# A change to a kernel

A Trainium2 kernel in raw Bass. Each change is traced through the code before it is run; then its result is given, and at the end why.

## The inputs

The reference program's inputs, by name, type and shape:

~~~text
x: float32 [4, 512, 128]
ctx_1024: float32 [4, 77, 128]
L0_xattn_Wq: float32 [128, 128]
L0_xattn_bq: float32 [128]
L0_xattn_Wk: float32 [128, 128]
L0_xattn_bk: float32 [128]
L0_xattn_Wv: float32 [128, 128]
L0_xattn_bv: float32 [128]
L0_xattn_Wo: float32 [128, 128]
L0_xattn_bo: float32 [128]
L0_ffn_w_router: float32 [8, 128]
L0_ffn_Wg: float32 [8, 256, 128]
L0_ffn_Wu: float32 [8, 256, 128]
L0_ffn_Wd: float32 [8, 128, 256]
L0_ffn_sg: float32 [256, 128]
L0_ffn_su: float32 [256, 128]
L0_ffn_sd: float32 [128, 256]
L1_attn_W_qkv: float32 [384, 128]
L1_xattn_ln_media_w: float32 [128]
L1_xattn_ln_media_b: float32 [128]
L1_xattn_ln_lat_w: float32 [128]
L1_xattn_ln_lat_b: float32 [128]
L1_xattn_Wq: float32 [128, 1024]
L1_xattn_bq: float32 [1024]
L1_xattn_Wkv: float32 [128, 2048]
L1_xattn_bkv: float32 [2048]
L1_xattn_Wout: float32 [1024, 128]
L1_xattn_bout: float32 [128]
L1_ffn_cn_w1: float32 [128, 128]
L1_ffn_cn_b1: float32 [128]
L1_ffn_cn_w2: float32 [128, 64]
L1_ffn_cn_b2: float32 [64]
L1_ffn_cn_w3: float32 [64, 32]
L1_ffn_cn_b3: float32 [32]
L1_ffn_cn_w4: float32 [32, 1]
L1_ffn_cn_b4: float32 [1]
L1_ffn_gc_w1: float32 [128, 64]
L1_ffn_gc_b1: float32 [64]
L1_ffn_gc_w2: float32 [64, 32]
L1_ffn_gc_b2: float32 [32]
L1_ffn_gc_w3: float32 [32, 1]
L1_ffn_gc_b3: float32 [1]
L1_ffn_adaptive_range: float32 [1]
~~~

## The kernel

This version passes the check below. Parts that the changes do not touch are left out, as marked.

~~~python
from contextlib import ExitStack
import concourse.bass as bass
from concourse import mybir
F32 = mybir.dt.float32
F32R = mybir.dt.float32r
U32 = mybir.dt.uint32
ACT = mybir.ActivationFunctionType
ALU = mybir.AluOpType
AX = mybir.AxisListType
P = 128
B, S, D = 4, 512, 128
NT = S // P
TILES = B * NT
CK = 77
NH = 16
DH = D // NH
DW = 64
INNER = NH * DW
NHP = NH // 2
PAIRS = B * NHP
KEYS = S + CK
KEYS_PAD = KEYS + 1
KB = (KEYS + P - 1) // P
# ... lines 24 to 33 left out
SCALE_W = DW ** -0.5
# ... lines 35 to 66 left out
def lane_a_tasks():
# ... lines 68 to 71 left out
        for kind, b in between0(tt):
# ... lines 73 to 76 left out
    t += [("qT", 0), ("qT", 1), ("xT", "D", B - 1)] + [("qkv", B - 1, i) for i in range(NT)] + [("qT", 2), ("latT", 0), ("qT", 3)]
    t += [("latT", b) for b in range(1, B)]
# ... lines 79 to 93 left out
        for kind, b in between0(tt):
# ... lines 95 to 102 left out
    for kind, b in (("kv", 0), ("kv", 1), ("oD", 0), ("kv", 2), ("oD", 1), ("oD", 2), ("kv", 3), ("oD", 3)):
# ... lines 104 to 111 left out
LA, LV = lane_a_tasks(), lane_v_tasks()
SLOTS = 2 * KB
STEPS = PAIRS
MAX_UNITS = {0: [0], 1: [1, 2], 2: [3, 4], 3: [5, 6], 4: [7], 5: [8, 9]}
def step_tasks(p):
    t = {}
    if p + 2 < PAIRS:
        t[0], t[3], t[5] = [("Q", p + 2)], [("K", p + 2)], [("Kt", p + 2)]
    if p + 1 < PAIRS:
        t[6] = [("c", p + 1)]
    b, hp = divmod(p, NHP)
# ... lines 123 to 132 stand in the diff
    return ([(key, 1) for key in tasks.get(slot - 1, []) if key[0] in ("Q", "K")] + now
            + [(key, 1) for key, _ in now if key[0] == "Kt"])
PROLOGUE = ([("norm", 0), ("Q", 0), ("K", 0), ("Kt", 0), ("latT", 1), ("norm", 1), ("norm", 2), ("V", 0, 0), ("V", 0, 1),
# ... lines 136 to 142 stand in the diff
        for slot in range(SLOTS):
            t += step_tasks(p).get(slot, [])
    return {key: n for n, key in enumerate(t + EPILOGUE)}
PJ = proj_tasks()
def decoder(nc, x, ctx, wq0, bq0, wk0, bk0, wv0, bv0, wo0, bo0, w_router, w_g, w_u, w_d, s_g, s_u, s_d, w_qkv,
            med_w, med_b, lat_w, lat_b, wq1, bq1, wkv1, bkv1, wout1, bout1,
            cw1, cb1_, cw2, cb2_, cw3, cb3_, cw4, cb4_, gw1, gb1, gw2, gb2, gw3, gb3, arange, out):
    es = ExitStack()
    with es:
        def sb(name, shape, dt=F32):
            return es.enter_context(nc.sbuf_tensor(name, shape, dt))
        def sem(name):
            return es.enter_context(nc.semaphore(name))
# ... lines 156 to 160 left out
        XT = sb("XT", [P, B, S])
        Y = sb("Y", [P, B, NT, D])
        big_at = nc.sbuf_base
        BIG = sb("BIG", [P, 6656])
# ... lines 165 to 169 left out
        MEDT = sb("MEDT", [P, B, KEYS_PAD - S])
# ... lines 171 to 174 left out
        ident = sb("ident", [P, P])
# ... lines 176 to 178 left out
        hmask = sb("hmask", [P, NH])
        hmask_s = sb("hmask_s", [P, NH])
# ... lines 181 to 203 left out
        v0x = sb("v0x", [CK, B, NH, DH + 1])
        mx0 = sb("mx0", [P, 2, NH])
        r0 = sb("r0", [P, 2, NH])
# ... lines 207 to 219 left out
        cA, cB = sb("cA", [P, 1]), sb("cB", [P, B])
        cbias = sb("cbias", [P, 2])
        QA = [[sb(f"QA{r}{h}", [P, S], F32R) for h in range(2)] for r in range(3)]
        KA = [[sb(f"KA{r}{h}", [P, KEYS_PAD], F32R) for h in range(2)] for r in range(3)]
        QB = [[sb(f"QB{r}{h}", [P, S], F32R) for h in range(2)] for r in range(3)]
        KBt = [[sb(f"KB{r}{h}", [P, KEYS_PAD], F32R) for h in range(2)] for r in range(3)]
        mxm = sb("mxm", [P, 2, 2, NT])
# ... lines 227 to 233 stand in the diff
        vflat = VXA[:].rearrange("p a j h d -> p (a j h d)")
        up_weights = vflat[:, 0:2 * NW].rearrange("p (a k d) -> p a k d", a=2, d=P)
        wgT, wuT, wdT = (vflat[:, NW * n:NW * n + NW].rearrange("p (k d) -> p k d", d=P) for n in range(3))
        def over(name, at, shape):
            return nc.alloc_sbuf_tensor_at(name, shape, F32R, offset=at)
        UPHI = over("UPHI", reg_at, [P, 2, EXPERTS * HB, P])
        UPLO = over("UPLO", vxa_at, [P, 2, EXPERTS * HB, P])
        XHI = over("XHI", reg_at + 4 * (6400 - 2 * S), [P, 2, S])
        XLO = over("XLO", xt_at, [P, B, S])
        WQHI, WQLO = over("WQHI", big_at + 4 * 5184, [P, INNER]), over("WQLO", wq1_at, [P, INNER])
        MEDHI, MEDLO = over("MEDHI", big_at + 4 * 6208, [P, B, KEYS_PAD - S]), over("MEDLO", medt_at, [P, B, KEYS_PAD - S])
        WKVHI, WKVLO = over("WKVHI", big_at + 4 * 3072, [P, 2 * INNER]), over("WKVLO", reg_at + 4 * (6400 - 2 * INNER), [P, 2 * INNER])
        LATHI, LATLO = over("LATHI", x_odd_at, [P, B, S]), over("LATLO", xt_at, [P, B, S])
        DG = Y[:].rearrange("p b t d -> p b (t d)")
        RBv = BIG[:, 0:2048].rearrange("p (b n) -> p b n", b=B)
        EX = BIG[:, 2048:6144].rearrange("p (r t n) -> p r t n", r=2, t=NT)
        GX = REG[:, 0:1024].rearrange("p (r n) -> p r n", r=2)
        SM = BIG[:, 0:2 * NH * CK].rearrange("p (r n) -> p r n", r=2)
        PT0 = BIG[0:CK, 2560:2560 + 2 * NH * P].rearrange("p (r h n) -> p r h n", r=2, h=NH)
        QT0 = vflat[:, 3 * NW:3 * NW + 2048].rearrange("p (b n) -> p b n", b=B)
        ctxT, k0T = (vflat[:, 3 * NW + n:3 * NW + n + B * CK].rearrange("p (b k) -> p b k", b=B) for n in (2048, 2048 + B * CK))
        ctxn = vflat[0:CK, 3 * NW + 2048 + 2 * B * CK:3 * NW + 2048 + 2 * B * CK + B * D].rearrange("p (b d) -> p b d", b=B)
        KBD = REG[:, 0:B * NH * CK].rearrange("p (b h k) -> p b h k", b=B, h=NH)
        bv1b = BIG[:, 5120:5120 + NHP * P].rearrange("p (c n) -> p c n", c=NHP)
        C0, C0T = Y, XT
        SG = BIG[:, 0:2048].rearrange("p (r n) -> p r n", r=4)
        HX = BIG[:, 2048:5120].rearrange("p (r k n) -> p r k n", r=3, k=HB)
        QD = X_EVEN[:].rearrange("p (b t) n -> p b t n", b=B)
        KD = Y
        VXv = vflat[:, 3 * NW:3 * NW + B * NT * (D + 1)].rearrange("p (b t n) -> p b t n", b=B, t=NT)
        SQ = vflat[:, 3 * NW + B * NT * (D + 1):3 * NW + B * NT * (D + 1) + 2 * NT * D].rearrange("p (a t n) -> p a t n", a=2, t=NT)
        NSQ = 2 * NT * NH
        sums_at = 3 * NW + B * NT * (D + 1) + 2 * NT * D
        SSQ = [vflat[:, sums_at + NSQ * b:sums_at + NSQ * b + NSQ] for b in range(B - 1)] + [BIG[:, 6520:6520 + NSQ]]
        KVB = BIG[:, 4096:4096 + B * (D + NH)].rearrange("p (b n) -> p b n", b=B)
# ... lines 269 to 275 stand in the diff
        H1 = BIG[:, 0:2048].rearrange("p (b n) -> p b n", b=B)
        H2 = BIG[:, 2048:4096].rearrange("p (b n) -> p b n", b=B)
        H3 = BIG[:, 4096:6144].rearrange("p (b n) -> p b n", b=B)
        TH = REG[:, 0:2048].rearrange("p (b n) -> p b n", b=B)
        CP = REG[:, 2048:4096].rearrange("p (b n) -> p b n", b=B)
        PS = es.enter_context(nc.psum_tensor("PS", [P, 8, 512], F32))
        def bank_a(n):
            return PS[:, 4 + n % 2, :]
        def bank_v(n):
            return PS[:, 6 + n % 2, :]
# ... lines 286 to 302 left out
        pj_full, pj_free, hi_ready = (sem(n) for n in ("pj_full", "pj_free", "hi_ready"))
        mu_full, mu_free, cm_ready = (sem(n) for n in ("mu_full", "mu_free", "cm_ready"))
        c_in = [sem(f"c_in{r}") for r in range(3)]
        sw_ready, pw_ready, pv_ready, on_ready = (sem(n) for n in ("sw_ready", "pw_ready", "pv_ready", "on_ready"))
# ... lines 307 to 318 left out
        def _(sp):
# ... lines 320 to 339 left out
            sp.dma_start(b1s[:, 1, :], bkv1[:, 0:NHP]).then_inc(perc_in, 16)
            sp.dma_start(b1s[:, 2, :], bkv1[:, NHP:2 * NHP]).then_inc(perc_in, 16)
# ... lines 342 to 356 left out
            for p in range(PAIRS):
                r = p % 3
                sp.wait_ge(pj_free, PJ["c", p] + 1)
                for h in range(2):
                    row = DW * (1 - h)
# ... lines 362 to 368 left out
        def _(pool):
            pool.memset(ident[:], 0.0).then_inc(consts, 1)
# ... lines 371 to 381 left out
            pool.affine_select(out=ident[:], in_=ident[:], compare_op=ALU.not_equal, fill=1.0, base=0,
                               pattern=[[-1, P]], channel_multiplier=1).then_inc(consts, 1)
            pool.affine_select(out=hmask[:], in_=hmask[:], compare_op=ALU.is_ge, fill=0.0, base=0,
                               pattern=[[-DH, NH]], channel_multiplier=1).then_inc(consts, 1)
            pool.wait_ge(consts, 14)
            pool.affine_select(out=hmask[:], in_=hmask[:], compare_op=ALU.is_ge, fill=0.0, base=DH - 1,
                               pattern=[[DH, NH]], channel_multiplier=-1).then_inc(consts, 1)
# ... lines 389 to 393 left out
            def settled(ins):
                setup[0] += 1
                ins.then_inc(setup_done, 1)
                pool.wait_ge(setup_done, setup[0])
            def last_layers():
                pool.wait_ge(cn_in, N_CN)
                settled(pool.tensor_copy(cn4[0:32, :], w4col[:, 0:1].broadcast_to([32, P])))
                settled(pool.tensor_copy(gn3[:], w4col[:, 1:2].broadcast_to([32, P])))
# ... lines 402 to 410 left out
            settled(pool.tensor_copy(bv0b[:], b0s[:, 2:3].broadcast_to([P, P])))
            for r in range(3):
                for h in range(2):
                    lo = DW * (1 - h)
                    settled(pool.memset(QB[r][h][lo:lo + DW, :].bitcast(F32), 0.0))
                    settled(pool.memset(KBt[r][h][lo:lo + DW, :].bitcast(F32), 0.0))
            for r in range(3):
                for h in range(2):
                    lo = DW * (1 - h)
                    settled(pool.memset(KBt[r][h][lo:lo + 1, :].bitcast(F32), 1.0))
# ... lines 421 to 424 left out
            for b in range(1, B):
                pool.tensor_tensor(KBD[:, b], k0T[:, b, :].unsqueeze(1).broadcast_to([P, NH, CK]),
                                   hmask[:].unsqueeze(2).broadcast_to([P, NH, CK]), ALU.mult).then_inc(kbd_more, 1)
            pool.wait_ge(v_free, LV["cb0",] + 1)
            def residual0(b):
                pool.wait_ge(a_full, LA["xT", "B", b] + 1)
                pool.tensor_tensor(xtile("A", b), xtile("A", b), CB0[:].unsqueeze(1).broadcast_to([P, NT, D]), ALU.add).then_inc(xr_ready, 1)
# ... lines 432 to 437 left out
            def split_w(e):
                pool.wait_ge(uphi_ready, e + 1)
                blocks = slice(HB * e, HB * e + HB)
# ... lines 441 to 459 left out
            def invert(b):
                pool.wait_ge(ssq_ready, b + 1)
                pool.tensor_tensor(SSQ[b], SSQ[b], half_neg[:, 0:1].broadcast_to([P, NSQ]), ALU.pow).then_inc(pow_ready, 1)
# ... lines 463 to 470 left out
                    for n in range(3):
                        split_wide(n)
            for key in D_NORMS:
                if key == ("D", 3):
                    split_lat(0)
                    split_wide(3)
                    split_wide(4)
# ... lines 478 to 484 stand in the diff
                    split_lat(1)
            for b in range(2, B):
                split_lat(b)
            pool.wait_ge(v_free, LV["cb1",] + 1)
            for b in range(B):
                pool.wait_ge(x_ready, LN["lat", b] + 1)
                pool.tensor_tensor(xtile("D", b), xtile("D", b), CB1[:].unsqueeze(1).broadcast_to([P, NT, D]), ALU.add).then_inc(xr_ready, 1)
            last_layers()
            for p in range(STEPS):
                if p % NHP == 1 and p > 1:
                    rstd(("E", p // NHP - 1))
# ... lines 496 to 499 left out
        def _(act):
# ... lines 501 to 508 left out
            for b in range(B):
                act.wait_ge(x_in[b], 16)
                for t in range(NT):
                    tt = NT * b + t
                    act.activation(BIG[:, 2048 + 128 * tt:2048 + 128 * tt + 128], XS["0"][:, tt, :], ACT.Square,
# ... lines 514 to 542 left out
            for tt in range(TILES):
# ... lines 544 to 549 left out
                for kind, b in between0(tt):
                    if kind == "cT":
                        evac(("cT", b), C0T[:, b, :])
                    elif kind == "x":
                        input0(b)
                    elif kind == "q":
                        queries0(b)
                    elif kind == "media":
# ... lines 558 to 562 left out
                    elif kind == "xC":
# ... lines 564 to 570 left out
            for e in range(EXPERTS):
                blocks = slice(HB * e, HB * e + HB)
# ... lines 573 to 590 left out
            for n in range(B * EXPERTS * HB):
# ... lines 592 to 594 left out
                act.activation(SG[:, n % 4, :], PS[:, n % 2, :], ACT.Silu).then_inc(silu_ready, 1)
# ... lines 596 to 623 left out
            def latents(b):
                evac(("latT", b), LATT[:, b, :], func=ACT.Identity, scale=lnw[:, 2:3], bias=lnw[:, 3:4])
                act.wait_ge(a_free, LA["latT", b] + 1)
# ... lines 627 to 649 left out
            def hi(key, h):
                kind, p = key
                r, hp = p % 3, p % NHP
                n = PJ[key]
                own, other = slice(DW * h, DW * h + DW), slice(DW * (1 - h), DW * (1 - h) + DW)
                act.wait_ge(pj_full, n + 1)
                if p >= 3 and kind == "Q" and h == 0:
                    act.wait_ge(sw_ready, SLOTS * (p - 2))
                if kind == "Q":
                    dsts, width, bias = (QA[r][h][own, :], QB[r][h][own, :]), S, b1s[own, 0, hp:hp + 1]
                elif kind == "K":
                    dsts, width, bias = (KA[r][h][own, 0:S], KA[r][h][other, 0:S]), S, b1s[own, 1, hp:hp + 1]
                else:
                    dsts, width, bias = (KA[r][h][own, S:KEYS_PAD], KA[r][h][other, S:KEYS_PAD]), KEYS_PAD - S, b1s[own, 1, hp:hp + 1]
                for dst in dsts:
                    act.activation(dst, PS[own, 6 + n % 2, 0:width], ACT.Identity, bias=bias).then_inc(hi_ready, 1)
            for key in PROLOGUE:
                if key[0] in ("Q", "K", "Kt"):
                    for h in range(2):
                        hi(key, h)
                elif key[0] == "latT":
                    latents(key[1])
            for p in range(STEPS):
                tasks = step_tasks(p)
                for slot in range(SLOTS):
                    g = SLOTS * p + slot
                    j = slot % KB
# ... lines 677 to 680 left out
                    act.activation(PX[0:rows, g % 4, :], PS[0:rows, g % 2, :], ACT.Exp, scale=SCALE_W).then_inc(pw_ready, 1)
                    for key, h in splits(tasks, slot):
                        hi(key, h)
            act.wait_ge(on_ready, 2 * PAIRS)
# ... lines 685 to 687 left out
            global_layers = ((gact1[:], 64, ACT.Gelu, 1.0 / S, gnb[0:64, 0:1]), (gact2[:], 32, ACT.Gelu, 1.0, gnb[0:32, 1:2]),
# ... lines 689 to 705 left out
        def _(dve):
            count = [0]
            def link(ins):
                count[0] += 1
                ins.then_inc(dve_seq, 1)
                dve.wait_ge(dve_seq, count[0])
            def norm_stats(key, src, rows=P):
# ... lines 713 to 715 left out
                link(ins)
                for t in range(NT):
                    ins = dve.bn_aggr(out=mv[0:rows, n, t, :], in_=st[0:rows, n % 2, t, :])
                link(ins)
                dve.tensor_scalar_add(ve[0:rows, n, :], mv[0:rows, n, :, 1], LN_EPS).then_inc(var_ready, 1)
            def norm_apply(key, src, dst, rows=P):
                n = LN[key]
                dve.wait_ge(rstd_ready, n + 1)
                for t in range(NT):
                    ins = dve.tensor_scalar(dst[0:rows, t, :], src[0:rows, t, :], mv[0:rows, n, t, 0:1], rs[0:rows, n, t:t + 1],
                                            ALU.subtract, ALU.mult)
# ... lines 727 to 729 left out
            link(dve.tensor_scalar_mul(hmask_s[:], hmask[:], SCALE_N))
            for b in range(B):
                dve.wait_ge(sq_ready, NT * (b + 1))
                cols = slice(NT * b, NT * b + NT)
                dve.tensor_scalar_max(ss[:, cols], ss[:, cols], 1e-37).then_inc(ss_ready, 1)
            for b in range(B):
                dve.wait_ge(rn_ready, b + 1)
                dve.tensor_tensor(DG[:, b, :].rearrange("p (t n) -> p t n", t=NT), ident[:].unsqueeze(1).broadcast_to([P, NT, P]),
                                  rn[:, NT * b:NT * b + NT].unsqueeze(2).broadcast_to([P, NT, P]), ALU.mult).then_inc(diag_ready, 1)
            def sims(b):
                for j in range(NT):
                    n = NT * b + j
                    dve.wait_ge(a_free, LA["rb", b] + 1)
                    link(dve.tensor_scalar(GX[:, n % 2, :], RBv[:, b, :], rn[:, n:n + 1], 1.0 / COS_EPS, ALU.mult, ALU.min))
# ... lines 744 to 747 left out
                    dve.tensor_tensor(EX[:, b % 2, j, :], PS[:, j, :], GX[:, n % 2, :], ALU.mult).then_inc(sim_ready, 1)
            def out_a(b):
# ... lines 750 to 754 left out
                for t in range(NT):
                    ins = dve.scalar_tensor_tensor(Y[:, b, t, :], bank_v(n)[:, P * t:P * t + P], rinv[:, NT * b + t:NT * b + t + 1],
                                                   XS["0"][:, NT * b + t, :], ALU.mult, ALU.add)
                ins.then_inc(v_free, 1)
                dve.wait_ge(v_free, n + 1)
                link(dve.tensor_tensor(Y[:, b], Y[:, b], xtile("0", b), ALU.add))
                norm_stats(("A", b), Y[:, b])
            sims(0)
            def context0():
# ... lines 764 to 768 left out
                dve.tensor_tensor(KBD[:, 0], k0T[:, 0, :].unsqueeze(1).broadcast_to([P, NH, CK]),
                                  hmask[:].unsqueeze(2).broadcast_to([P, NH, CK]), ALU.mult).then_inc(kbd_ready, 1)
                n = LV["v0",]
                dve.wait_ge(v_full, n + 1)
                dve.tensor_copy(v0x[:, :, :, 0:DH], bank_v(n)[0:CK, :].rearrange("p (b h d) -> p b h d", b=B, h=NH)).then_inc(v_free, 1)
# ... lines 774 to 788 left out
            def max_sub(tt):
                r = tt % 2
                dve.wait_ge(s0_ready, tt + 1)
                wide = PS[:, 0:2, 0:6 * CK].rearrange("p a (h k) -> p a h k", k=CK)
                rest = PS[:, 2, 0:4 * CK].rearrange("p (h k) -> p h k", k=CK)
                dve.tensor_reduce(mx0[:, r, 0:12].rearrange("p (a h) -> p a h", a=2), wide, AX.X, ALU.max)
                link(dve.tensor_reduce(mx0[:, r, 12:16], rest, AX.X, ALU.max))
# ... lines 796 to 799 left out
                dve.tensor_tensor(sm[:, 0:12, :].rearrange("p (a h) k -> p a h k", a=2), wide,
                                  mx0[:, r, 0:12].rearrange("p (a h) -> p a h", a=2).unsqueeze(3).broadcast_to([P, 2, 6, CK]), ALU.subtract)
                dve.tensor_tensor(sm[:, 12:16, :], rest, mx0[:, r, 12:16].unsqueeze(2).broadcast_to([P, 4, CK]),
# ... lines 803 to 810 left out
            def divide0(tt):
                b, t = divmod(tt, NT)
                dve.wait_ge(pv0_full, tt + 1)
                o = PS[:, 3, 0:NH * (DH + 1)].rearrange("p (h d) -> p h d", h=NH)
                link(dve.reciprocal(r0[:, tt % 2, :], o[:, :, DH]))
                dve.tensor_tensor(C0[:, b, t, :].rearrange("p (h d) -> p h d", h=NH), o[:, :, 0:DH],
                                  r0[:, tt % 2, :].unsqueeze(2).broadcast_to([P, NH, DH]), ALU.mult).then_inc(pv0_free, 1)
            def route(b):
# ... lines 819 to 824 left out
                link(ins)
# ... lines 826 to 828 left out
                link(ins)
                link(dve.tensor_copy(topf[:, b], topi[:, b, :, 0:2]))
            def combine(b):
                dve.wait_ge(etop_ready, b + 1)
                link(dve.tensor_scalar_add(wtop[:, b, 0, :], etop[:, b, :], 1.0))
                link(dve.reciprocal(wtop[:, b, 0, :], wtop[:, b, 0, :]))
                dve.tensor_tensor(wtop[:, b, 1, :], etop[:, b, :], wtop[:, b, 0, :], ALU.mult)
                for i in range(2):
                    ins = dve.tensor_tensor(eq[:, i], iota[:].unsqueeze(1).broadcast_to([P, NT, E]),
                                            topf[:, b, :, i].unsqueeze(2).broadcast_to([P, NT, E]), ALU.is_equal)
                link(ins)
                for i in range(2):
                    ins = dve.tensor_tensor(eq[:, i], eq[:, i], wtop[:, b, i, :].unsqueeze(2).broadcast_to([P, NT, E]), ALU.mult)
                link(ins)
                link(dve.tensor_tensor(comb[:, b], eq[:, 0], eq[:, 1], ALU.add))
            max_sub(0)
            for tt in range(TILES):
# ... lines 846 to 856 left out
                    norm_apply(("B", tt // NT - 1), Y[:, tt // NT - 1], xtile("B", tt // NT - 1))
                for kind, b in between0(tt):
                    if kind == "y":
                        y_b(b)
                    elif kind == "route":
# ... lines 862 to 866 left out
            def gate(n):
# ... lines 868 to 872 left out
                dve.tensor_tensor(HX[:, e_all % 3, k, :], PS[:, 2 + n % 2, :], SG[:, n % 4, :], ALU.mult).then_inc(h_ready, 1)
            def sum_squares(b):
                dve.wait_ge(sqq_ready, 2 * b + 2)
                link(dve.tensor_reduce(SSQ[b], SQ.rearrange("p a t (h d) -> p (a t h) d", d=DH), AX.X, ALU.add))
                dve.tensor_scalar_max(SSQ[b], SSQ[b], L2_EPS ** 2).then_inc(ssq_ready, 1)
            def scale_qk(b):
# ... lines 879 to 882 left out
                for a, x in enumerate((QD, KD)):
                    x = x[:, b].rearrange("p t (h d) -> p (t h) d", d=DH)
                    ins = dve.tensor_tensor(x, x, SSQ[b][:, NT * NH * a:NT * NH * (a + 1)].unsqueeze(2).broadcast_to([P, NT * NH, DH]), ALU.mult)
                ins.then_inc(qkn_ready, 1)
            def accumulate(e_all):
# ... lines 888 to 892 left out
                else:
                    for t in range(NT):
                        ins = dve.scalar_tensor_tensor(Y[:, b, t, :], bank_v(n)[:, P * t:P * t + P], comb[:, b, t, e:e + 1],
                                                       XS["B"][:, NT * b + t, :] if e == 0 else Y[:, b, t, :], ALU.mult, ALU.add)
# ... lines 897 to 907 left out
            for e_all in range(B * EXPERTS):
# ... lines 909 to 916 left out
                if e_all == 0:
                    norm_apply(("B", B - 1), Y[:, B - 1], xtile("B", B - 1))
                    combine(B - 2)
                    dve.wait_ge(perc_in, N_PERC)
                    dve.tensor_copy(bv1b, b1s[:, 2, :].unsqueeze(2).broadcast_to([P, NHP, P])).then_inc(bv1_ready, 1)
# ... lines 922 to 928 left out
            def gather_kv(b):
# ... lines 930 to 932 left out
                dve.tensor_tensor(KVB[:, b, 0:D].rearrange("p (h d) -> p h d", h=NH), kv[:, 0:D].rearrange("p (h d) -> p h d", h=NH),
                                  hmask_s[:].unsqueeze(2).broadcast_to([P, NH, DH]), ALU.mult)
                dve.tensor_scalar_add(kse[:, b:b + 1], kv[:, D:D + 1], KSUM_EPS).then_inc(v_free, 1)
                dve.wait_ge(v_free, n + 1)
                dve.tensor_scalar_mul(KVB[:, b, D:D + NH], hmask[:], kse[:, b:b + 1]).then_inc(kvb_ready, 1)
            def out_d(b):
                for h in range(2):
                    n = LV["oD", b, h]
                    dve.wait_ge(v_full, n + 1)
                    o = bank_v(n)[:, 0:2 * (D + NH)].rearrange("p (t n) -> p t n", t=2)
                    rec = eq[:, :, :, :].rearrange("p a t e -> p (a t e)")[:, 0:2 * NH].rearrange("p (t h) -> p t h", t=2)
                    link(dve.reciprocal(rec, o[:, :, D:D + NH]))
                    for t in range(2):
                        ins = dve.tensor_tensor(Y[:, b, 2 * h + t, :].rearrange("p (h d) -> p h d", h=NH),
                                                o[:, t, 0:D].rearrange("p (h d) -> p h d", h=NH),
                                                rec[:, t, :].unsqueeze(2).broadcast_to([P, NH, DH]), ALU.mult)
                    ins.then_inc(v_free, 1)
                    dve.wait_ge(v_free, n + 1)
                link(dve.tensor_tensor(Y[:, b], Y[:, b], xtile("C", b), ALU.add))
# ... lines 952 to 980 left out
            def norm_left(i):
                if i == 0:
                    apply_d(("lat", 1))
                elif i == 1:
                    norm_stats(("lat", 2), xtile("D", 2))
                elif i == 2:
                    apply_d(("D", 3))
                elif i == 3:
                    dve.wait_ge(x_ready, LN["D", 3] + 1)
                    norm_stats(("lat", 3), xtile("D", 3))
                elif i == 4:
# ... lines 992 to 994 left out
            def lo(key, h):
                kind, p = key
                r, hp = p % 3, p % NHP
                n = PJ[key]
                dve.wait_ge(hi_ready, 12 * p + {"Q": 0, "K": 4, "Kt": 8}[kind] + 2 * h + 2)
                rows, other = slice(DW * h, DW * h + DW), slice(DW * (1 - h), DW * (1 - h) + DW)
                if kind == "Q":
                    lead, dst, width, bias = QA[r][h][rows, :], QA[r][h][other, :], S, b1s[rows, 0, hp:hp + 1]
                elif kind == "K":
                    lead, dst, width, bias = KA[r][h][rows, 0:S], KBt[r][h][rows, 0:S], S, b1s[rows, 1, hp:hp + 1]
                else:
                    width = KEYS_PAD - S
                    lead, dst, bias = KA[r][h][rows, S:KEYS_PAD], KBt[r][h][rows, S:KEYS_PAD], b1s[rows, 1, hp:hp + 1]
                ins = dve.scalar_tensor_tensor(dst, PS[rows, 6 + n % 2, 0:width], bias, lead.bitcast(F32), ALU.add, ALU.subtract)
                if h == 1:
                    ins.then_inc(pj_free, 1)
            def value(key):
                _, b, u = key
                n = PJ[key]
                j, half = divmod(u, 2)
                rows = min(P, KEYS - P * j)
# ... lines 1016 to 1022 stand in the diff
                n = PJ[key]
                dve.wait_ge(pj_full, n + 1)
                if p >= 2:
                    dve.wait_ge(c_in[(p - 2) % 3], 32 * ((p - 2) // 3 + 1))
                dve.tensor_scalar_mul(crow[:, p % 2, :], PS[0:2 * NT, 6 + n % 2, 0:P], -1.0).then_inc(pj_free, 1)
            def task(key):
                kind = key[0]
                n = PJ[key]
                if kind == "V":
# ... lines 1032 to 1040 stand in the diff
                    dve.wait_ge(xr_ready, B + b + 1)
                    dve.tensor_tensor(Y[:, b], PS[:, 6 + n % 2, :].rearrange("p (t d) -> p t d", t=NT), xtile("D", b), ALU.add).then_inc(pj_free, 1)
            def maxima(p, u):
                h, m = divmod(u, 5)
                g = 10 * p + u
                dve.wait_ge(mu_full, g + 1)
                if m < NT:
                    dve.tensor_reduce(mxm[:, p % 2, h, m:m + 1], PS[:, 2 + g % 2, :], AX.X, ALU.max).then_inc(mu_free, 1)
                else:
                    dve.tensor_reduce(mxt[:, p % 2, h, :], PS[:, 2 + g % 2, 0:NT * (KEYS_PAD - S)].rearrange("p (t k) -> p t k", t=NT),
                                      AX.X, ALU.max).then_inc(mu_free, 1)
                    dve.wait_ge(mu_free, g + 1)
                    dve.tensor_tensor(cmx[:, p % 2, h, :], mxm[:, p % 2, h, :], mxt[:, p % 2, h, :], ALU.max).then_inc(cm_ready, 1)
# ... lines 1054 to 1066 stand in the diff
                elif key[0] == "norm":
                    norm_left(key[1])
                elif key[0] == "latT":
                    continue
                elif key[0] in ("Q", "K", "Kt"):
                    for h in range(2):
                        lo(key, h)
                else:
                    task(key)
            for p in range(STEPS):
                tasks = step_tasks(p)
                for slot in range(SLOTS):
                    if p + 1 < PAIRS:
                        for u in MAX_UNITS.get(slot, []):
                            maxima(p + 1, u)
                    if slot == 0 and p:
                        head_out(2 * p - 1)
                    if slot == KB:
                        head_out(2 * p)
                    for key, h in splits(tasks, slot - 1):
                        lo(key, h)
                    if p % NHP == 1 and p > 1:
                        b = p // NHP - 1
                        if slot == 7:
                            dve.wait_ge(pj_free, PJ["yE", b] + 1)
                            norm_stats(("E", b), Y[:, b])
                        elif slot == 8:
                            norm_apply(("E", b), Y[:, b], xtile("E", b))
                    for key in tasks.get(slot, []):
# ... lines 1096 to 1107 stand in the diff
            for b in range(B):
                dve.wait_ge(a_free, LA["xT", "F", b] + 1)
                dve.tensor_reduce(gsum[:, b:b + 1], FS[:, b, :], AX.X, ALU.add).then_inc(gs_ready, 1)
            dve.wait_ge(a_free, LA["gn", 2] + 1)
            link(dve.tensor_scalar(cB[:], gth[:], ar1[:], 0.7, ALU.mult, ALU.mult))
            link(dve.tensor_scalar_add(cB[:], cB[:], 0.1))
            def back(b):
                n = LV["back", b]
# ... lines 1116 to 1121 left out
            for c in range(CYCLES):
                for b in range(B):
# ... lines 1124 to 1127 left out
                    link(dve.tensor_scalar(CP[:, b, :], TH[:, b, :], cA[:], cB[:, b:b + 1], ALU.mult, ALU.add))
                    n = LV["twist", c, b]
                    dve.wait_ge(v_full, n + 1)
                    dve.tensor_tensor(CP[:, b, :], CP[:, b, :], bank_v(n), ALU.mult).then_inc(v_free, 1)
# ... lines 1132 to 1137 left out
        def _(pe):
# ... lines 1139 to 1148 left out
            def mm(dst, lhsT, rhs, start=True, stop=True, **kw):
                return pe.matmul(dst, lhsT, rhs, start=start, stop=stop, **kw)
            def product(dst, a_hi, a_lo, b_hi, b_lo):
                mm(dst, a_hi, b_hi, stop=False)
                mm(dst, a_hi, b_lo, start=False, stop=False)
                return mm(dst, a_lo, b_hi, start=False)
            def transposes(srcs, rows=P):
                def emit(bank):
                    for n, src in enumerate(srcs):
                        ins = pe.transpose(bank[0:src.shape[1], rows * n:rows * n + rows], src, ident[0:rows, 0:rows])
# ... lines 1159 to 1166 left out
            def dots(b):
                pe.wait_ge(diag_ready, b + 1)
                lane_a(("rb", b), lambda bank: mm(bank, ones[:], DG[:, b, :]))
                pe.wait_ge(a_free, LA["xT", "A", b] + 1)
                for j in range(NT):
                    if b:
                        pe.wait_ge(sim_ready, NT * (b - 1) + j + 1)
                    mm(PS[:, j, :], XT[:, b, P * j:P * j + P], XT[:, b, :]).then_inc(dots_ready, 1)
            def out_a(b):
                pe.wait_ge(exp_ready, NT * (b + 1))
                def emit(bank):
                    for i in range(NT):
                        for j in range(NT):
                            ins = mm(bank[:, P * i:P * i + P], EX[:, b % 2, j, P * i:P * i + P], XS["0"][:, NT * b + j, :],
# ... lines 1181 to 1183 left out
            def context0():
# ... lines 1185 to 1188 left out
                lane_v(("k0",), lambda bank: mm(bank[:, 0:B * CK], wk0s[:], ctxT[:].rearrange("p b k -> p (b k)")))
                def v0(bank):
                    for b in range(B):
                        ins = mm(bank[0:CK, D * b:D * b + D], ctxT[:, b, :], wv0s[:])
# ... lines 1193 to 1195 left out
                lane_v(("cb0",), lambda bank: mm(bank[:, 0:D], bv0b[:], wo0s[:]))
# ... lines 1197 to 1206 left out
            def queries0(b):
                pe.wait_ge(a_free, LA["xT", "B", b] + 1)
                lane_a(("qT0", b), lambda bank: mm(bank, wq0s[:], XT[:, b, :]))
# ... lines 1210 to 1212 left out
            def route(b):
                pe.wait_ge(a_free, LA["xT", "C", b] + 1)
                pe.wait_ge(qkv_in, N_QKV)
                def router(bank):
                    for t in range(NT):
                        ins = mm(bank[:, E * t:E * t + E], XT[:, b, P * t:P * t + P], wrT[:])
                    return ins
                lane_v(("router", b), router)
            def scores0(tt):
# ... lines 1222 to 1229 left out
                for n, (h0, hn) in enumerate(((0, 6), (6, 6), (12, 4))):
                    ins = mm(PS[:, n, 0:hn * CK], QT0[:, b, P * t:P * t + P], KBD[:, b, h0:h0 + hn, :].rearrange("p h k -> p (h k)"))
# ... lines 1232 to 1238 left out
            def weigh0(tt):
# ... lines 1240 to 1244 left out
                for h in range(NH):
                    ins = mm(PS[:, 3, (DH + 1) * h:(DH + 1) * (h + 1)], PT0[:, tt % 2, h, :], v0x[:, b, h, :])
# ... lines 1247 to 1250 left out
            def y_b(b):
                pe.wait_ge(a_free, LA["cT", b] + 1)
                def emit(bank):
                    for t in range(NT):
                        ins = mm(bank[:, P * t:P * t + P], C0T[:, b, P * t:P * t + P], wo0s[:])
# ... lines 1256 to 1260 left out
            for tt in range(TILES):
# ... lines 1262 to 1266 left out
                for kind, b in between0(tt):
                    if kind == "cT":
                        c_t(b)
                    elif kind == "x":
                        input0(b)
                    elif kind == "q":
                        queries0(b)
                    elif kind == "y":
                        y_b(b)
                    elif kind == "media":
                        pe.wait_ge(x_ready, LN["media", 0] + 1)
                        lane_a(("mediaT",), transposes([ctxn[:, b, :] for b in range(B)], rows=CK))
                    elif kind == "xC":
                        input_c(b)
                    elif kind == "route":
# ... lines 1282 to 1286 left out
            def up(e_all):
# ... lines 1288 to 1293 left out
                for k in range(HB):
# ... lines 1295 to 1297 left out
                    product(PS[:, n % 2, :], UPHI[:, 0, HB * e + k, :], UPLO[:, 0, HB * e + k, :], *parts).then_inc(g_ready, 1)
                    if n >= 2:
                        pe.wait_ge(h_ready, n - 1)
                    product(PS[:, 2 + n % 2, :], UPHI[:, 1, HB * e + k, :], UPLO[:, 1, HB * e + k, :], *parts).then_inc(u_ready, 1)
            def down(e_all):
                b, e = divmod(e_all, EXPERTS)
                pe.wait_ge(h_ready, HB * (e_all + 1))
                def emit(bank):
                    for t in range(NT):
                        for k in range(HB):
                            ins = mm(bank[:, P * t:P * t + P], HX[:, e_all % 3, k, P * t:P * t + P], wdT[:, HB * e + k, :],
# ... lines 1309 to 1311 left out
            def bias_row():
                pe.wait_ge(bv1_ready, 1)
                pe.wait_ge(perc_in, N_PERC)
                def emit(bank):
                    for c in range(NHP):
                        ins = mm(bank[:, 0:D], bv1b[:, c, :], wout1s[:, c, :], start=c == 0, stop=c == NHP - 1)
# ... lines 1318 to 1322 left out
            def qkv(b):
                pe.wait_ge(a_free, LA["xT", "D", b] + 1)
                pe.wait_ge(vx_ones, 1)
                for t in range(NT):
                    lane_a(("qkv", b, t), lambda bank: mm(bank[:, 0:3 * D], XT[:, b, P * t:P * t + P], wqkvT[:].rearrange("p k n -> p (k n)")))
# ... lines 1328 to 1344 left out
            def keys_values(b):
                pe.wait_ge(sp_ready, b + 1)
                lane_a(("qT", b), transposes([QD[:, b, t, :] for t in range(NT)]))
                def kv(bank):
                    for t in range(NT):
                        ins = mm(bank[:, 0:D + 1], KD[:, b, t, :], VXv[:, b, t, :], start=t == 0, stop=t == NT - 1)
                    return ins
                lane_v(("kv", b), kv)
            def latents(b):
                pe.wait_ge(x_ready, LN["lat", b] + 1)
                lane_a(("latT", b), transposes(tiles_of(LAT[:, b])))
            def output_d(b):
                pe.wait_ge(a_free, LA["qT", b] + 1)
                pe.wait_ge(kvb_ready, b + 1)
                for h in range(2):
                    def emit(bank):
                        for t in range(2):
                            tt = 2 * h + t
                            ins = mm(bank[:, (D + NH) * t:(D + NH) * (t + 1)], QTD[:, b, P * tt:P * tt + P], KVB[:, b, :])
# ... lines 1364 to 1379 left out
            def s_wide(p, slot):
                g = SLOTS * p + slot
                h, j = divmod(slot, KB)
                r, rows = p % 3, min(P, KEYS - P * j)
                if g == 0:
                    pe.wait_ge(setup_done, N_E_OPERANDS)
                    pe.wait_ge(a_free, LA["latT", B - 1] + 1)
                if slot == 0:
# ... lines 1388 to 1390 left out
                dst = PS[0:rows, g % 2, :]
                mm(dst, KA[r][h][:, P * j:P * j + rows], QA[r][h][:], stop=False)
                mm(dst, KBt[r][h][:, P * j:P * j + rows], QB[r][h][:], start=False).then_inc(sw_ready, 1)
            def pv(g):
                p, slot = divmod(g, SLOTS)
                h, j = divmod(slot, KB)
                b, hp = divmod(p, NHP)
                head = 2 * p + h
                rows = min(P, KEYS - P * j)
                pe.wait_ge(pw_ready, g + 1)
                if j == 0 and head >= 2:
# ... lines 1402 to 1410 stand in the diff
                g, r = 10 * p + u, p % 3
                if u == 0:
                    pe.wait_ge(hi_ready, 12 * (p + 1))
                    pe.wait_ge(pj_free, PJ["Kt", p] + 1)
                if g >= 2:
                    pe.wait_ge(mu_free, g - 1)
                if m < NT:
                    mm(PS[:, 2 + g % 2, :], QA[r][h][:, P * m:P * m + P], KA[r][h][:, 0:S]).then_inc(mu_full, 1)
                else:
                    w = KEYS_PAD - S
                    for t in range(NT):
                        ins = mm(PS[:, 2 + g % 2, w * t:w * t + w], QA[r][h][:, P * t:P * t + P], KA[r][h][:, S:KEYS_PAD])
                    ins.then_inc(mu_full, 1)
            def task(key):
                n = PJ[key]
                if n >= 2:
                    pe.wait_ge(pj_free, n - 1)
                bank = PS[:, 6 + n % 2, :]
                kind = key[0]
                if kind in ("Q", "K", "Kt"):
                    b, hp = divmod(key[1], NHP)
                    pe.wait_ge(latlo_ready, b + 1)
                    cols = slice(P * hp, P * hp + P)
                    if kind == "Q":
                        ins = product(bank, WQHI[:, cols], WQLO[:, cols], LATHI[:, b, :], LATLO[:, b, :])
                    elif kind == "K":
                        ins = product(bank, WKVHI[:, cols], WKVLO[:, cols], LATHI[:, b, :], LATLO[:, b, :])
                    else:
                        ins = product(bank[:, 0:KEYS_PAD - S], WKVHI[:, cols], WKVLO[:, cols], MEDHI[:, b, :], MEDLO[:, b, :])
                elif kind == "V":
                    _, b, u = key
                    pe.wait_ge(latlo_ready, b + 1)
                    pe.wait_ge(wide_lo, 7)
                    j, half = divmod(u, 2)
                    cols = slice(INNER + 512 * half, INNER + 512 * half + 512)
                    rows = min(P, KEYS - P * j)
                    hi, lo = (LATHI[:, b, P * j:P * j + P], LATLO[:, b, P * j:P * j + P]) if j < NT else (MEDHI[:, b, 0:CK], MEDLO[:, b, 0:CK])
                    ins = product(bank[0:rows, :], hi, lo, WKVHI[:, cols], WKVLO[:, cols])
                elif kind == "c":
# ... lines 1450 to 1463 stand in the diff
                ins.then_inc(pj_full, 1)
            for key in PROLOGUE:
                if key[0] == "max":
                    max_unit(0, key[1])
                elif key[0] == "norm":
                    continue
                elif key[0] == "latT":
                    latents(key[1])
                else:
                    task(key)
            for p in range(STEPS):
                tasks = step_tasks(p)
                for slot in range(SLOTS):
                    s_wide(p, slot)
                    if p + 1 < PAIRS:
                        for u in MAX_UNITS.get(slot, []):
                            max_unit(p + 1, u)
                    if SLOTS * p + slot:
                        pv(SLOTS * p + slot - 1)
# ... lines 1483 to 1496 stand in the diff
            def back(b):
                pe.wait_ge(state_ready, B * (CYCLES - 1) + b + 1)
                lane_v(("back", b), transposes([FS[:, b, P * t:P * t + P] for t in range(NT)]))
            layers = ((cn1, FS), (cn2, H1), (cn3, H2), (cn4, H3))
            for c, group, layer in [(c, group, layer) for c in range(CYCLES) for group in coupling_groups(c) for layer in range(4)]:
                w, src = layers[layer]
                if c == 0 and layer == 3:
                    pe.wait_ge(pj_free, len(PJ))
                for b in group:
# ... lines 1506 to 1508 left out
                    elif c == 0 and layer == 0:
# ... lines 1510 to 1514 left out
                    lane_a(("cn", c, layer, b), lambda bank: mm(bank, w[:], src[:, b, :]))
                    if layer == 3:
                        lane_v(("twist", c, b), lambda bank: mm(bank, twist[:], FS[:, b, :]))
                if c == 0 and layer < 3:
# ... lines 1519 to 1523 left out
                    lane_a(("gn", layer), lambda bank: mm(bank[0:rows, 0:B], gw[:], gsrc[:]))
# ... lines 1525 to 1535 left out
def kernel(**inputs):
# ... lines 1537 to 1557 left out
    args.append(nc.dram_tensor("out", (B, S, D), F32, kind="ExternalOutput").ap())
# ... lines 1559 to 1561 left out
~~~

## The check

Each version is built for the chip and then run in the instruction-level simulator with its race detector on. The run must end, and the outputs must be finite and agree with the reference within bounds. A version can fail by a data race, a semaphore race, a deadlock, NaN or inf, wrong values, a read of memory that it has not written, or a refusal by the build. The simulator fills memory that was never written with NaN and refuses most reads of bytes that still belong to an earlier tile. The race detector takes semaphore waits and drains, with what follows from them, as order. Queue order serves between TensorE's matmuls and transposes, except in the row-tile case below; on another engine it does not order a compute instruction's write after an earlier compute instruction's read, whatever the distance. It also counts as data races, when nothing orders them, two engines on one PSUM bank and 32-partition quadrant, reads included; two matmuls from different row tiles of one tiling mode into one bank and quadrant; and two Pool instructions in which different Q7 cores both read or both write the same 16 partitions, the cores being counted from each operand's start partition. A wait on an engine's compute instruction covers its earlier compute instructions. Most reads of SBUF or PSUM bytes last written under another tensor's name are refused, padding included.

## Change 1, to the kernel above

~~~diff
--- before.py
+++ after.py
@@ -123,10 +123,8 @@
     if b + 1 < B and hp < KB:
         t[2] = [("V", b + 1, 2 * hp)]
         t[7] = [("V", b + 1, 2 * hp + 1)]
-    if p:
-        t[8] = [("oT", p - 1)]
     if b and hp == 0:
-        t[9] = [("yE", b - 1)]
+        t[4] = [("yE", b - 1)]
     return t
 def splits(tasks, slot):
     now = [(key, 0) for key in tasks.get(slot, []) if key[0] in ("Q", "K", "Kt")]
@@ -136,7 +134,7 @@
              ("max", 0), ("max", 1), ("norm", 3), ("V", 0, 2), ("max", 2), ("max", 3), ("norm", 4), ("V", 0, 3), ("max", 4),
              ("max", 5), ("norm", 5), ("latT", 2), ("V", 0, 4), ("max", 6), ("max", 7), ("V", 0, 5), ("max", 8),
              ("max", 9), ("c", 0), ("Q", 1), ("V", 0, 6), ("K", 1), ("latT", 3), ("V", 0, 7), ("Kt", 1), ("V", 0, 8), ("V", 0, 9)])
-EPILOGUE = [("oT", PAIRS - 1), ("yE", B - 1)]
+EPILOGUE = [("yE", B - 1)]
 def proj_tasks():
     t = [key for key in PROLOGUE if key[0] not in ("max", "norm", "latT")]
     for p in range(STEPS):
@@ -227,7 +225,6 @@
         mxt = sb("mxt", [P, 2, 2, NT])
         cmx = sb("cmx", [P, 2, 2, NT])
         crow = sb("crow", [2 * NT, 2, P])
-        rden = sb("rden", [P, 2, NT])
         vxa_at = nc.sbuf_base
         VXA = sb("VXA", [P, 2, KB, NH, DW + 1])
         NW = HB * EXPERTS * D
@@ -269,7 +266,16 @@
         QTD = XT
         LAT, LATT = Y, XT
         PX = BIG[:, 0:2048].rearrange("p (r n) -> p r n", r=4)
-        CT = BIG[:, 2048:2048 + 2 * NT * P].rearrange("p (r t n) -> p r t n", r=2, t=NT)
+        rden = BIG[:, 2048:2048 + S]
+        NV = 2 * KB * NH * DW
+        VV = vflat[:, DW:DW + NV].rearrange("p (a j h d) -> p a j h d", a=2, j=KB, h=NH)
+        ONES_ENDS = bass.AP(vflat.tensor, vflat.offset, [vflat.ap[0], [DW + NV, 2], [1, DW]])
+        def value_and_ones(b, j, head, rows):
+            v = VV[0:rows, b % 2, j, head, :]
+            at = DW + DW * (NH * (KB * (b % 2) + j) + head)
+            if head % 2 == 0:
+                return bass.AP(v.tensor, v.offset, [v.ap[0], [DW + NV - at, 2], [1, DW]])
+            return bass.AP(v.tensor, v.offset - at, [v.ap[0], [at, 2], [1, DW]])
         OT = REG[:, 0:NHP * S].rearrange("p (c n) -> p c n", c=NHP)
         wkv1s = REG[:, 6400 - 2 * INNER:6400]
         FS = XT
@@ -478,7 +484,7 @@
                 rstd(key)
                 if key == ("D", 3):
                     pool.wait_ge(v_full, LV["kv", B - 1] + 1)
-                    settled(pool.memset(VXA[:, :, :, :, DW:DW + 1], 1.0))
+                    settled(pool.memset(ONES_ENDS, 1.0))
                     split_wide(5)
                     split_wide(6)
                 elif key == ("lat", 2):
@@ -1016,7 +1022,7 @@
                 if b == 0 and u == 0:
                     dve.wait_ge(setup_done, N_E_OPERANDS)
                 dve.wait_ge(pj_full, n + 1)
-                dve.tensor_copy(VXA[0:rows, b % 2, j, 8 * half:8 * half + 8, 0:DW],
+                dve.tensor_copy(VV[0:rows, b % 2, j, 8 * half:8 * half + 8, :],
                                 PS[0:rows, 6 + n % 2, :].rearrange("p (h d) -> p h d", h=8)).then_inc(pj_free, 1)
             def c_rows(key):
                 p = key[1]
@@ -1032,9 +1038,6 @@
                     value(key)
                 elif kind == "c":
                     c_rows(key)
-                elif kind == "oT":
-                    dve.wait_ge(pj_full, n + 1)
-                    dve.tensor_copy(OT[:, key[1] % NHP, :], PS[:, 6 + n % 2, :]).then_inc(pj_free, 1)
                 else:
                     b = key[1]
                     dve.wait_ge(pj_full, n + 1)
@@ -1054,13 +1057,12 @@
             def head_out(head):
                 p, h = divmod(head, 2)
                 b = p // NHP
-                o = PS[:, 4 + head % 2, 0:NT * (DW + 1)].rearrange("p (t d) -> p t d", t=NT)
+                own, other = slice(DW * h, DW * h + DW), slice(DW * (1 - h), DW * (1 - h) + DW)
                 dve.wait_ge(pv_ready, KB * (head + 1))
-                link(dve.reciprocal(rden[:, head % 2, :], o[:, :, DW]))
-                if p >= 2:
-                    dve.wait_ge(pj_full, PJ["oT", p - 2] + 1)
-                dve.tensor_tensor(CT[:, p % 2, :, DW * h:DW * h + DW], o[:, :, 0:DW],
-                                  rden[:, head % 2, :].unsqueeze(2).broadcast_to([P, NT, DW]), ALU.mult).then_inc(on_ready, 1)
+                link(dve.reciprocal(rden[own, :], PS[other, 4 + h, :]))
+                if h == 0 and p and p % NHP == 0:
+                    dve.wait_ge(pj_full, PJ["yE", b - 1] + 1)
+                dve.tensor_tensor(OT[own, p % NHP, :], PS[own, 4 + h, :], rden[own, :], ALU.mult).then_inc(on_ready, 1)
             for key in PROLOGUE:
                 if key[0] == "max":
                     maxima(0, key[1])
@@ -1096,12 +1098,11 @@
                         if key[0] not in ("Q", "K", "Kt"):
                             task(key)
             head_out(2 * PAIRS - 1)
-            task(EPILOGUE[0])
             dve.wait_ge(cn_in, N_CN)
             dve.tensor_scalar_mul(cbias[:, 0:1], cnb[:, 3:4], 0.5)
             dve.tensor_scalar_mul(cA[:], ar1[:], 0.3)
             dve.tensor_scalar_mul(cbias[:, 1:2], gnb[:, 2:3], 0.5).then_inc(coef_ready, 1)
-            task(EPILOGUE[1])
+            task(EPILOGUE[0])
             dve.wait_ge(pj_free, PJ["yE", B - 1] + 1)
             norm_stats(("E", B - 1), Y[:, B - 1])
             norm_apply(("E", B - 1), Y[:, B - 1], xtile("E", B - 1))
@@ -1402,9 +1403,7 @@
                     pe.wait_ge(on_ready, head - 1)
                 if j == 0 and hp == 0 and h == 0:
                     pe.wait_ge(pj_free, PJ["V", b, 2 * KB - 1] + 1)
-                for t in range(NT):
-                    ins = mm(PS[:, 4 + head % 2, (DW + 1) * t:(DW + 1) * (t + 1)], PX[0:rows, g % 4, P * t:P * t + P],
-                             VXA[0:rows, b % 2, j, 2 * hp + h, :], start=j == 0 and t == 0, stop=j == KB - 1, skip_group_check=True)
+                ins = mm(PS[:, 4 + h, :], value_and_ones(b, j, 2 * hp + h, rows), PX[0:rows, g % 4, :], start=j == 0, stop=j == KB - 1)
                 ins.then_inc(pv_ready, 1)
             def max_unit(p, u):
                 h, m = divmod(u, 5)
@@ -1450,14 +1449,9 @@
                     p = key[1]
                     pe.wait_ge(cm_ready, 2 * (p + 1))
                     ins = pe.transpose(bank[0:2 * NT, 0:P], cmx[:, p % 2].rearrange("p h t -> p (h t)"), ident[:])
-                elif kind == "oT":
-                    p = key[1]
-                    pe.wait_ge(on_ready, 2 * (p + 1))
-                    for t in range(NT):
-                        ins = pe.transpose(bank[:, P * t:P * t + P], CT[:, p % 2, t, :], ident[:])
                 else:
                     b = key[1]
-                    pe.wait_ge(pj_free, PJ["oT", NHP * b + NHP - 1] + 1)
+                    pe.wait_ge(on_ready, 2 * NHP * (b + 1))
                     for t in range(NT):
                         for c in range(NHP):
                             ins = mm(bank[:, P * t:P * t + P], OT[:, c, P * t:P * t + P], wout1s[:, c, :], start=c == 0, stop=c == NHP - 1)
@@ -1483,14 +1477,13 @@
                     for key in tasks.get(slot, []):
                         task(key)
             pv(SLOTS * STEPS - 1)
-            task(EPILOGUE[0])
             def input_f(b):
                 pe.wait_ge(x_ready, LN["E", b] + 1)
                 lane_a(("xT", "F", b), transposes(tiles_of(xtile("E", b))))
             pe.wait_ge(on_ready, 2 * PAIRS)
             for b in range(B - 1):
                 input_f(b)
-            task(EPILOGUE[1])
+            task(EPILOGUE[0])
             pe.wait_ge(cn_in, N_CN)
             pe.wait_ge(setup_done, N_POOL)
             global_layers = ((gn1, gsum, 64), (gn2, gact1, 32), (gn3, gact2, P))
~~~

### Trace

**Step 1. The hunks, in order.**
- `step_tasks`: the `("oT", p-1)` task at slot 8 goes; `("yE", b-1)` moves from slot 9 to slot 4. This renumbers `PJ`, so banks 6 and 7 and the `pj_full`/`pj_free` counts change.
- `EPILOGUE`: only `("yE", B-1)` is left.
- The `rden` tensor goes. `CT` goes, and `rden` becomes BIG columns 2048:2560.
- New `NV`, `VV`, `ONES_ENDS` and `value_and_ones` over `vflat`.
- The Pool memset now targets `ONES_ENDS`.
- `value` copies into `VV`; the `oT` branch of the DVE task goes.
- `head_out`: reciprocal of the other 64 partitions of bank 4+h, then a product into `OT`, `on_ready` +1.
- DVE tail: one task in place of two.
- `pv`: one matmul per block, 128 output rows by 512 columns.
- PE task: `oT` goes; `yE` waits on `on_ready`. The PE tail drops one task.

**Step 2. Operand layout.** KB = (589+127)//128 = 5, so NV = 2·5·16·64 = 10240. VXA has 2·5·16·65 = 10400 columns, and the ends use 0:64 and 10304:10368, inside the tensor. For head 0, b 0, j 0, `at` = 64: V at 64, step 10240, ones at 10304. For head 1, `at` = 128: start at column 0, step 128, giving ones then V. The last is b%2 = 1, j = 4, head 15: `at` = 64 + 64·159 = 10240, start 0, step 10240. Partitions come only from dim 0, as the Trainium skill's SBUF page requires. Even heads put V in PSUM rows 0:64 and sums in 64:128; odd heads the reverse, which matches `own` and `other`.

**Step 3. Are the ones and values written before they are read?** `settled(pool.memset(ONES_ENDS, 1.0))` covers all partitions, and DVE waits `setup_done, N_E_OPERANDS` before its first value copy. PE waits for the same count at g = 0. Block j = 4 has 77 rows, and `value` copies `rows` = 77 of them. The memset waits for `v_full` of the last kv, which covers earlier PE reads of columns 0:64. These bytes keep the VXA name. Nothing unwritten is read here.

**Step 4. Is `rden` safe as a single buffer?** BIG 2048:2560 lay inside the old `CT`; PX ends at 2048 and WKVHI begins at 3072. Head 2 rewrites rows 0:64 after head 0's product read them. DVE first waits `pv_ready` ≥ 15, and PE's head 2 at j = 0 waited `on_ready` ≥ 1, which is head 0's product. The order comes from semaphores. The later H2 is behind ACT's `on_ready, 2 * PAIRS`. The product has one PSUM input and one SBUF input, which is legal, and `link` orders the reciprocal before it.

**Step 5. Does OT stay ordered with yE?** At p = 8, PE's yE(0) waits `on_ready` ≥ 16. Head 15 is `head_out(2*8-1)` at DVE slot 0, after pv(79), which PE issues in its slot 0. Slot 4 comes later, so there is no cycle. Head 16 at slot 5 waits `pj_full, PJ["yE", 0] + 1` before overwriting OT[:, 0]. That line closes the reuse of OT.

**Step 6. Does slot 4 preserve the `pj_free` order?** Take p = 8, b = 1, hp = 0. The tasks up to slot 5 are slot 0 Q(10), slot 2 V(2,0), slot 3 K(10), slot 4 yE(0), slot 5 Kt(10). Let Q have index n: V is n+1, K n+2, yE n+3, Kt n+4. K and Kt share the bank 6 + n%2.

DVE handles `splits(tasks, slot - 1)` in each slot, and `lo` increments `pj_free` only at h == 1.
- Slot 1: lo(Q,0). Slot 2: lo(Q,1), giving n+1; then V, giving n+2.
- Slot 4: `splits(tasks, 3)` gives (K,0), with no increment. Then `task(key)` runs yE: its `.then_inc(pj_free, 1)` gives n+3.
- Slot 5: `splits(tasks, 4)` gives (K,1), and only now comes K's increment, giving n+4.

So yE's increment arrives ahead of K's. Before the change slot 4 held no task.

**Step 7. What does PE do with that count?** For Kt, index n+4, `pe.wait_ge(pj_free, n - 1)` means `pj_free` ≥ n+3. That is met by yE's increment, while lo(K,1) has not run. Kt then writes columns 0:78 of all 128 rows of K's bank. DVE's lo(K,1) still has to read `PS[64:128, 6 + n%2, 0:512]`, and ACT's hi(K,1) reads the same rows.

**Step 8. Does another wait order Kt after those reads?** PE's slot 5 holds s_wide, max units 8 and 9, pv(84), then Kt.
- Unit 9 waits `mu_free` up to unit 7, whose maximum DVE takes in slot 4 before even lo(K,0).
- pv(84) waits `pw_ready` ≥ 85, ACT's exp of slot 4, which precedes hi(K,1) in ACT's queue. It covers neither read.
- The next `on_ready` wait is in pv(85), in slot 6.
- `latlo_ready` is from the prologue.
- The left-out lines in `s_wide` sit ahead of pv(84); whether they hold a wait cannot be seen. A wait there for lo(K,1) would be circular: DVE's slot 5 runs `head_out(16)` first, needing pv(84), which PE issues after s_wide.

Thus lo(K,1) cannot be covered. In fact DVE reaches it only after pv(84), just when PE is free to start Kt. An overlap in time is likely, and Kt can overwrite K before lo reads it.

**Step 9. Is it a semaphore race instead?** All `pj_free` increments come from DVE in one queue, so no two producers compete for a count. The fault is the unordered bank access. It recurs at p = 16 and p = 24, where K(18) and K(26) are still at slot 3.

**Step 10. Remaining places.** yE itself, index n+3, waits `pj_free` ≥ n+2, which is V's count; its bank is V's, so that is sound. c at slot 6 has index n+5 and waits n+4, now K's increment; that is later than yE's, so yE's bank is free. The epilogue yE waits `on_ready` ≥ 64, reached by `head_out(63)` before it. The norm of E at slot 7 of p = 9 waits for `PJ["yE", 0] + 1` = n+4, which arrives after yE's own increment.

**Step 11. Weighing.** The layout, the ones, `rden` and OT hold. The move of yE between the two halves of K's split lets Kt write K's PSUM bank with DVE's lo(K,1) read unordered, first at step 8. Wrong values could follow in the low parts of K, but the race detector should meet the unordered access first. The forecast is a data race on bank 6 or 7.

Verdict before the run: it fails with a data race (chance of passing: 4 in 100).

### Result

The version was refused by the build.

~~~text
AssertionError: matmul: the stationary operand (lhsT) lowers to [[10400, 128], [10240, 2], [1, 64]], which must be a [K, M] pattern with exactly one free dimension (got 3 dims including the partition dim); slice or rearrange lhsT so its free dims merge (the compiler back end: "RHS AP can only have one free dimension")
  line 1138, in decoder: @block.tensor
  line 1476, in _: pv(SLOTS * p + slot - 1)
  line 1406, in pv: ins = mm(PS[:, 4 + h, :], value_and_ones(b, j, 2 * hp + h, rows), PX[0:rows, g % 4, :], start=j == 0, stop=j == KB - 1)
  line 1151, in mm: return pe.matmul(dst, lhsT, rhs, start=start, stop=stop, **kw)
~~~

## Trying a fix

The message says that the stationary operand lowers to [[10400, 128], [10240, 2], [1, 64]], while `matmul` takes one free dimension. `value_and_ones` builds [DW + NV - at, 2] and [1, DW]; for head 0, `at` is 64, so the step is 64 + 10240 - 64 = 10240. The change's `pv` line passes it as lhsT. Its two 64-column pieces cannot merge. A repair can supply values and ones as separate [K, 64] operands, each writing its own 64 rows of bank 4 + h; a contiguous copy of ones beside every head, with both batches kept, would need a larger VXA. No other printed matmul uses the helper. Steps 6 to 8 also hold: at slot 4, yE's `pj_free` increment passes K's and admits Kt. Before K in slot 3 it stays in order, and precedes `head_out(16)`.

~~~diff
--- before.py
+++ after.py
@@ -125,5 +125,5 @@
         t[7] = [("V", b + 1, 2 * hp + 1)]
     if b and hp == 0:
-        t[4] = [("yE", b - 1)]
+        t[3] = [("yE", b - 1)] + t.get(3, [])
     return t
 def splits(tasks, slot):
@@ -271,10 +271,4 @@
         VV = vflat[:, DW:DW + NV].rearrange("p (a j h d) -> p a j h d", a=2, j=KB, h=NH)
         ONES_ENDS = bass.AP(vflat.tensor, vflat.offset, [vflat.ap[0], [DW + NV, 2], [1, DW]])
-        def value_and_ones(b, j, head, rows):
-            v = VV[0:rows, b % 2, j, head, :]
-            at = DW + DW * (NH * (KB * (b % 2) + j) + head)
-            if head % 2 == 0:
-                return bass.AP(v.tensor, v.offset, [v.ap[0], [DW + NV - at, 2], [1, DW]])
-            return bass.AP(v.tensor, v.offset - at, [v.ap[0], [at, 2], [1, DW]])
         OT = REG[:, 0:NHP * S].rearrange("p (c n) -> p c n", c=NHP)
         wkv1s = REG[:, 6400 - 2 * INNER:6400]
@@ -1404,5 +1398,7 @@
                 if j == 0 and hp == 0 and h == 0:
                     pe.wait_ge(pj_free, PJ["V", b, 2 * KB - 1] + 1)
-                ins = mm(PS[:, 4 + h, :], value_and_ones(b, j, 2 * hp + h, rows), PX[0:rows, g % 4, :], start=j == 0, stop=j == KB - 1)
+                own, other = slice(DW * h, DW * h + DW), slice(DW * (1 - h), DW * (1 - h) + DW)
+                mm(PS[own, 4 + h, :], VV[0:rows, b % 2, j, 2 * hp + h, :], PX[0:rows, g % 4, :], start=j == 0, stop=j == KB - 1)
+                ins = mm(PS[other, 4 + h, :], vflat[0:rows, 0:DW], PX[0:rows, g % 4, :], start=j == 0, stop=j == KB - 1)
                 ins.then_inc(pv_ready, 1)
             def max_unit(p, u):
~~~

Both lhsT operands now have one free dimension. The outputs are different column tiles in the same row tile, and their quadrants are disjoint, so each start clears only its own half. `pv_ready` still rises once per block, on the later matmul. With yE before K, `pj_free` follows the order Q, V, yE, K, Kt. The main risk is that the build or simulator rejects 64-row outputs starting at partition 64, or two open groups in one bank; an ordering fault in left-out lines is a smaller risk. Chance of passing: 73 in 100.

The patched version passed the check.

The run confirms that the build takes both lhsT slices and that the check accepts 64-row outputs at partition 64 and two open groups in one bank; it was not run on a chip. The operand patch cures the refusal with two matmuls per block where the change had one, and leaves the second end of `ONES_ENDS` unused. The yE hunk restores the `pj_free` order, but no run tested it alone.

## Why change 1 failed

The rule comes from the build's message: a matmul's lhsT has the partition dimension and exactly one free dimension, so its columns must merge into one evenly stepped run. Before the change the lhsT of `pv` was `PX[0:rows, g % 4, P * t:P * t + P]`, one such run. `VXA[0:rows, b % 2, j, 2 * hp + h, :]` was the moving operand, 65 contiguous columns, values and ones together.

On a chip. The build refuses this version, so no program exists and nothing reaches a chip.

The trace in hindsight. Step 2 left out the check that decides. What it states of the columns is true: it wrote out the two separated runs, and checked only bounds, partitions and the PSUM row order. It assumed that a split stationary operand was acceptable, whereas the lhsT slices printed elsewhere, such as `KA[r][h][:, P * j:P * j + rows]`, have one free dimension. The change also swapped roles: V moved from rhs to lhsT, and no step asked what that role allows.

Steps 6 to 8 found an unordered access by `lo` of K's second half against Kt. Their counts hold on recount, but no run showed that race, since the build stops first. Step 11 does not hold where it says that the layout is sound, nor in its forecast of a data race as the result. The patched version removes the unordered access as well: yE stands in slot 3 ahead of K, so at p = 8 V is n+1, yE n+2, K n+3 and Kt n+4. Kt then shares its bank with yE, and `pj_free` ≥ n+3 is reached by yE's own increment.

To carry over. When a change turns an operand into a matmul's lhsT or builds one by hand as a `bass.AP`, write out its pattern and check that the free dimensions merge into one, before studying ordering.
